# A change to a kernel

A Trainium2 kernel in raw Bass. Each change is traced through the code before it is run; then its result is given, and at the end why.

## The inputs

From the reference program:

~~~python
kernel_name = 'mk_cond_seq_d1_seqx_r4_1c38c2'
~~~

The reference program's inputs, by name, type and shape:

~~~text
x: float32 [8, 256, 256]
cond_1024: float32 [8, 256]
L0_cond_norm_g: float32 [256]
L0_cond_norm_b: float32 [256]
L0_cond_Wq: float32 [256, 256]
L0_cond_bq: float32 [256]
L0_cond_Wk: float32 [256, 256]
L0_cond_bk: float32 [256]
L0_cond_Wv: float32 [256, 256]
L0_cond_bv: float32 [256]
L0_cond_emb_W: float32 [256, 512]
L0_cond_emb_b: float32 [512]
L0_cond_sn_g: float32 [256]
L0_cond_sn_b: float32 [256]
L0_cond_out_W: float32 [256, 256]
L0_cond_out_b: float32 [256]
~~~

## The kernel

This version passes the check below. Parts that the changes do not touch are left out, as marked.

~~~python
from contextlib import ExitStack
import numpy as np
import concourse.bass as bass
from concourse import mybir
F32 = mybir.dt.float32
F32R = mybir.dt.float32r
ALU = mybir.AluOpType
ACT = mybir.ActivationFunctionType
AX = mybir.AxisListType
P = 128
HEADS = 16
EPS = 1e-5
def linear_attention_block(nc, x, cond, wq, wk, wv, emb_w, out_w, out_b, vectors, bqv, out):
    B, N, D = x.shape
    T, C = N // P, D // P
    DH = D // HEADS
    HC = P // DH
    W = DH + 1
    NC0 = HEADS * W
    LAG = 5
    assert T == 2 and C == 2 and B == 8
    ctx = ExitStack()
    with ctx:
        def sb(name, shape, dt=F32):
            return ctx.enter_context(nc.sbuf_tensor(name, shape, dt))
        def psum(name, shape):
            return ctx.enter_context(nc.psum_tensor(name, shape, F32))
        def sem(name):
            return ctx.enter_context(nc.semaphore(name))
        w_raw = {n: sb(f"w{n}_raw", [P, C, D]) for n in "qkvo"}
        w_f = {n: sb(f"w{n}_f", [P, C, D]) for n in "qkv"}
        w_hi = {n: sb(f"w{n}_hi", [P, C, D], F32R) for n in "qkvo"}
        w_lo = {n: sb(f"w{n}_lo", [P, C, D], F32R) for n in "qkvo"}
        emb_sb = sb("emb_sb", [P, C, 2 * D])
        NV = 2 * B + 14
        vec = sb("vec", [P, NV])
        at = 2 * B
        cond_v = vec[:, 0:at].rearrange("p (b c) -> p c b", c=C)
        g_v, b_v, bk_v, sng_v, snb_v = (vec[:, at + 2 * k:at + 2 * k + 2] for k in range(5))
        embb_v = vec[:, at + 10:at + 14]
        bqv_row = sb("bqv_row", [1, 2, D])
        outb_bc = sb("outb_bc", [P, D])
        gate_bc = sb("gate_bc", [P, B, D])
        ident = sb("ident", [P, P])
        ones = sb("ones", [P, P])
        inv_row = sb("inv_row", [1, P])
        head_mask = sb("head_mask", [P, HC, W])
        minus_half = sb("minus_half", [P, T])
# ... lines 49 to 75 left out
        ek_tok = sb("ek_tok", [P, T, D])
        qmax = sb("qmax", [P, T, HEADS])
        q_sh = sb("q_sh", [P, T, D])
        eq = sb("eq", [P, 2, C, N])
        v_tok = sb("v_tok", [P, T, D])
        ctx_bd = sb("ctx_bd", [P, C, HC, W])
        qrec = sb("qrec", [P, T, HEADS])
        y = sb("y", [P, 2, T, D])
        st2 = sb("st2", [P, 2, T, 6])
        mv2 = sb("mv2", [P, 2, T, 2])
        ve2 = sb("ve2", [P, 2, T])
        nm2 = sb("nm2", [P, 2, T])
        rstd2 = sb("rstd2", [P, 2, T])
        nmr2 = sb("nmr2", [P, 2, T])
        yhat = sb("yhat", [P, T, D])
        yhat_l = sb("yhat_l", [P, T, D])
        ve_l = sb("ve_l", [P, T])
        rstd_l = sb("rstd_l", [P, T])
        th = sb("th", [P, C, N])
        s_hi = sb("s_hi", [P, B, C, N], F32R)
        s_lo = sb("s_lo", [P, B, C, N], F32R)
        o_g = sb("o_g", [P, 4, T, D])
        gob = sb("gob", [P, D])
        ps_x = psum("ps_x", [P, C, N])
        ps_k = psum("ps_k", [P, C, N])
        ps_q = psum("ps_q", [P, T, D])
        ps_v = psum("ps_v", [P, T, D])
        ps_t = psum("ps_t", [P, T, D])
        ps_s = psum("ps_s", [P, C, N])
        ps_y = psum("ps_y", [P, 2, 512])
        ps_c = ps_y[:, :, NC0:NC0 + P]
        x_in = [sem(f"x{k}_in") for k in ("0", "1", "23", "rest")]
        x_part = (0, 1, 2, 2, 3, 3, 3, 3)
        w_in = {n: sem(f"w{n}_in") for n in "qkvo"}
        vec_in, row_in, gate_in, emb_in = sem("vec_in"), sem("row_in"), sem("gate_in"), sem("emb_in")
        ones_done, inv_done, half_done = sem("ones_done"), sem("inv_done"), sem("half_done")
        rec_mask_done, eps_done = sem("rec_mask_done"), sem("eps_done")
        ident_done, mask_done, den_done = sem("ident_done"), sem("mask_done"), sem("den_done")
        coef_done, bk_done = sem("coef_done"), sem("bk_done")
        u_mm = {n: sem(f"u{n}_mm") for n in "qkv"}
        w_f_done = {n: sem(f"w{n}_f_done") for n in "qkv"}
        w_hi_done = {n: sem(f"w{n}_hi_done") for n in "qkvo"}
        w_lo_done = {n: sem(f"w{n}_lo_done") for n in "qkvo"}
        tanh_c_done, silu_c_done, emb_mm = sem("tanh_c_done"), sem("silu_c_done"), sem("emb_mm")
        emb_o_done, emb_h_done, affine_done = sem("emb_o_done"), sem("emb_h_done"), sem("affine_done")
# ... lines 121 to 124 left out
        xt_hi_done, xt_lo_done = sem("xt_hi_done"), sem("xt_lo_done")
        k_mm, q_mm, v_mm = sem("k_mm"), sem("q_mm"), sem("v_mm")
        nkmax_done, ek_done, krec_done = sem("nkmax_done"), sem("ek_done"), sem("krec_done")
        ekt_mm, ek_tok_done, v_done = sem("ekt_mm"), sem("ek_tok_done"), sem("v_done")
        ctx_mm, ctx_bd_done = sem("ctx_mm"), sem("ctx_bd_done")
        qmax_done, q_sh_done, qt_mm, eq_done = sem("qmax_done"), sem("q_sh_done"), sem("qt_mm"), sem("eq_done")
        y_mm, qrec_done, y_done = sem("y_mm"), sem("qrec_done"), sem("y_done")
        ve2_pool_done = sem("ve2_pool_done")
# ... lines 133 to 145 left out
        L = B - 1
# ... lines 147 to 149 left out
            def weight(n, w):
                sp.dma_start(w_raw[n][:, :, :], w.rearrange("(c p) n -> p c n", p=P)).then_inc(w_in[n], 16)
# ... lines 152 to 154 left out
            weight("q", wq)
            sp.dma_start(x_all[:, 1, :, :], x_dram[:, 1, :, :]).then_inc(x_in[1], 16)
            sp.dma_start(emb_sb[:, :, :], emb_w.rearrange("(c p) n -> p c n", p=P)).then_inc(emb_in, 16)
            sp.wait_ge(w_in["k"], 16)
            sp.dma_start(x_all[:, 2:4, :, :], x_dram[:, 2:4, :, :]).then_inc(x_in[2], 16)
            sp.dma_start(x_all[:, 4:B, :, :], x_dram[:, 4:B, :, :]).then_inc(x_in[3], 16)
            weight("o", out_w)
            sp.dma_start(gate_bc[:, :, :].rearrange("p b d -> p (b d)"),
                         cond.rearrange("b d -> (b d)").partition_broadcast(P)).then_inc(gate_in, 16)
            sp.dma_start(outb_bc[:, :], out_b.partition_broadcast(P)).then_inc(gate_in, 16)
            for b in range(L):
                sp.wait_ge(res_done, b + 1)
                sp.dma_start(out_dram[:, b, :, :], x_all[:, b, :, :]).then_inc(stored, 16)
            sp.wait_ge(stored, 16 * L)
        def halves(bank):
            return bank.rearrange("p a n -> p (a n)").rearrange("p (a n) -> p a n", a=2)
        out_bank = {b: ps_v for b in range(L - LAG + 1)}
        out_bank.update({L - 4: ps_k, L - 3: ps_q, L - 2: halves(ps_t), L - 1: ps_k})
        ps_c_last = ps_k[:, :, 0:P]
        yt_last = (ps_x, ps_y[:, 1, :].rearrange("p (c n) -> p c n", c=C))
        out_last = (ps_v[:, 0, :], ps_y[:, 0, 0:D])
        @block.tensor
        def _(pe):
            mm = nc.tensor.matmul
            def keep_busy(n):
                for _ in range(n):
                    mm(ps_k[:, 0, 0:P], ones[:, :], ones[:, :], start=True, stop=True)
            def transpose_x(b):
                if b == 0:
                    pe.wait_ge(xhat0_done, 2)
                else:
                    pe.wait_ge(xhat_done, b)
                if b == 1:
                    pe.wait_ge(xt_lo_done, 1)
                if b >= 2:
                    pe.wait_ge(eq_done, b - 1)
                for c in range(C):
                    for t in range(T):
                        ins = nc.tensor.transpose(ps_x[:, c, t * P:(t + 1) * P],
                                                  xhat[:, t, c * P:(c + 1) * P], ident[:, :])
                ins.then_inc(xt_mm, 1)
            def row_bias(k, dst):
                mm(dst, inv_row[:, :], bqv_row[:, k, :], start=True, stop=False)
            def row_bias_k():
                for c in range(C):
                    mm(ps_t[:, 0, c * P:(c + 1) * P], bk_part[:, c:c + 1].to_broadcast([P, P]),
                       ident[:, :], start=(c == 0), stop=False)
            def row_weight(n, dst):
                pe.wait_ge(w_in[n], 16)
                for c in range(C):
                    ins = mm(dst, coef[:, c:c + 1].to_broadcast([P, P]), w_raw[n][:, c, :],
                             start=False, stop=(c == C - 1))
                ins.then_inc(u_mm[n], 1)
            def project_k0_hi():
                pe.wait_ge(xt_hi_done, 1)
                for c in range(C):
                    pe.wait_ge(w_hi_done["k"], c + 1)
                    for h in range(C):
                        mm(ps_k[:, h, :], w_hi["k"][:, c, h * P:(h + 1) * P], xt_hi[:, 0, c, :],
                           start=(c == 0 and h == 0), stop=False, skip_group_check=True)
                pe.wait_ge(xt_lo_done, 1)
                for c in range(C):
                    for h in range(C):
                        mm(ps_k[:, h, :], w_hi["k"][:, c, h * P:(h + 1) * P], xt_lo[:, 0, c, :],
                           start=False, stop=False, skip_group_check=True)
            def project_k0_lo():
                for c in range(C):
                    pe.wait_ge(w_lo_done["k"], c + 1)
                    for h in range(C):
                        ins = mm(ps_k[:, h, :], w_lo["k"][:, c, h * P:(h + 1) * P], xt_hi[:, 0, c, :],
                                 start=False, stop=(c == C - 1), skip_group_check=True)
                ins.then_inc(k_mm, 1)
            def project_k(b):
                par = b % 2
                pe.wait_ge(xt_hi_done, b + 1)
                pe.wait_ge(ek_done, 2 * b)
                pe.wait_ge(xt_lo_done, b + 1)
                for h in range(C):
                    cols = slice(h * P, (h + 1) * P)
                    for c in range(C):
                        mm(ps_k[:, h, :], w_hi["k"][:, c, cols], xt_hi[:, par, c, :], start=(c == 0), stop=False)
                        mm(ps_k[:, h, :], w_lo["k"][:, c, cols], xt_hi[:, par, c, :], start=False, stop=False)
                    for c in range(C):
                        ins = mm(ps_k[:, h, :], w_hi["k"][:, c, cols], xt_lo[:, par, c, :],
                                 start=False, stop=(c == C - 1))
                ins.then_inc(k_mm, 1)
            def project_tok(dst, hi, lo, n):
                for c in range(C):
                    mm(dst, hi(c), w_hi[n][:, c, :], start=(c == 0), stop=False)
                for c in range(C):
                    mm(dst, lo(c), w_hi[n][:, c, :], start=False, stop=False)
                for c in range(C):
                    ins = mm(dst, hi(c), w_lo[n][:, c, :], start=False, stop=(c == C - 1))
                return ins
            def project_x(dst, b, n):
                for t in range(T):
                    toks = slice(t * P, (t + 1) * P)
                    ins = project_tok(dst[:, t, :], lambda c: xt_hi[:, b % 2, c, toks],
                                      lambda c: xt_lo[:, b % 2, c, toks], n)
                return ins
            def project_v(b):
                if b == 0:
                    pe.wait_ge(w_hi_done["v"], 1)
                    pe.wait_ge(w_lo_done["v"], 1)
                if b >= 1:
                    pe.wait_ge(v_done, b)
                if b >= LAG:
                    pe.wait_ge(o_g_done, b - LAG + (1 if b < L else 0))
                project_x(ps_v, b, "v").then_inc(v_mm, 1)
            def project_q(b):
                if b == 0:
                    pe.wait_ge(w_hi_done["q"], 1)
                    pe.wait_ge(w_lo_done["q"], 1)
                if b >= 1:
                    pe.wait_ge(q_sh_done, b)
                project_x(ps_q, b, "q").then_inc(q_mm, 1)
            def transpose_ek(b):
                pe.wait_ge(ek_done, 2 * (b + 1))
                if b == 0:
                    pe.wait_ge(w_f_done["k"], 2)
                if b >= 1:
                    pe.wait_ge(ek_tok_done, b)
                for t in range(T):
                    for h in range(C):
                        ins = nc.tensor.transpose(ps_t[:, t, h * P:(h + 1) * P],
                                                  ek[:, h, t * P:(t + 1) * P], ident[:, :])
                ins.then_inc(ekt_mm, 1)
            def transpose_q(b):
                pe.wait_ge(q_sh_done, b + 1)
                if b < L:
                    pe.wait_ge(xt_lo_done, b + 2)
                else:
                    pe.wait_ge(eq_done, b)
                for h in range(C):
                    for t in range(T):
                        ins = nc.tensor.transpose(ps_x[:, h, t * P:(t + 1) * P],
                                                  q_sh[:, t, h * P:(h + 1) * P], ident[:, :])
                ins.then_inc(qt_mm, 1)
            def context(b):
                pe.wait_ge(v_done, b + 1)
                pe.wait_ge(ek_tok_done, b + 1)
                if b == 0:
                    pe.wait_ge(w_f_done["v"], 2)
                    pe.wait_ge(w_f_done["q"], 2)
                if b == L:
                    pe.wait_ge(ek_done, 2 * B)
                elif b >= 1:
                    pe.wait_ge(y_done, b)
                dst = ps_c_last if b == L else ps_c
                for h in range(C):
                    cols = slice(h * P, (h + 1) * P)
                    for t in range(T):
                        ins = mm(dst[:, h, :], ek_tok[:, t, cols], v_tok[:, t, cols],
                                 start=(t == 0), stop=(t == T - 1))
                ins.then_inc(ctx_mm, 1)
            def attend(b):
                pe.wait_ge(eq_done, b + 1)
                pe.wait_ge(ctx_bd_done, b + 1)
                if b == 0:
                    pe.wait_ge(den_done, 2)
                if b == L:
                    pe.wait_ge(y_done, L)
                for t in range(T):
                    for h in range(C):
                        ins = mm(ps_y[:, t, h * HC * W:(h + 1) * HC * W], eq[:, b % 2, h, t * P:(t + 1) * P],
                                 ctx_bd[:, h, :, :], start=True, stop=True)
                    if t == T - 1 or b == L:
                        ins.then_inc(y_mm, 1)
            def transpose_y(b):
                pe.wait_ge(yhat_done, 2 * (b + 1))
                if b == 0:
                    pe.wait_ge(emb_o_done, 1)
                else:
                    pe.wait_ge(s_lo_done, b)
                for h in range(C):
                    for t in range(T):
                        ins = nc.tensor.transpose(ps_s[:, h, t * P:(t + 1) * P],
                                                  yhat[:, t, h * P:(h + 1) * P], ident[:, :])
                ins.then_inc(yt_mm, 1)
            def project_out(b, tiles=range(T)):
                pe.wait_ge(s_hi_done, b + 1)
                pe.wait_ge(s_lo_done, b + 1)
                if b == 0:
                    pe.wait_ge(w_hi_done["o"], 1)
                    pe.wait_ge(w_lo_done["o"], 1)
                for t in tiles:
                    toks = slice(t * P, (t + 1) * P)
                    ins = project_tok(out_bank[b][:, t, :], lambda c: s_hi[:, b, c, toks],
                                      lambda c: s_lo[:, b, c, toks], "o")
                if T - 1 in tiles:
                    ins.then_inc(o_mm, 1)
            def transpose_y_last(t):
                pe.wait_ge(yhat_l_done, t + 1)
                for h in range(C):
                    ins = nc.tensor.transpose(yt_last[t][:, h, t * P:(t + 1) * P],
                                              yhat_l[:, t, h * P:(h + 1) * P], ident[:, :])
                ins.then_inc(yt_mm, 1)
            def project_out_last(t):
                pe.wait_ge(s_lo_done, L + t + 1)
                toks = slice(t * P, (t + 1) * P)
                project_tok(out_last[t], lambda c: s_hi[:, L, c, toks],
                            lambda c: s_lo[:, L, c, toks], "o").then_inc(o_mm, 1)
# ... lines 357 to 361 left out
            pe.wait_ge(coef_done, 2)
            row_weight("k", ps_t[:, 0, :])
            transpose_x(0)
            pe.wait_ge(row_in, 16)
            pe.wait_ge(inv_done, 1)
            row_bias(1, ps_y[:, 0, 0:D])
            row_weight("v", ps_y[:, 0, 0:D])
            project_k0_hi()
            row_bias(0, ps_y[:, 1, 0:D])
            row_weight("q", ps_y[:, 1, 0:D])
            project_k0_lo()
            pe.wait_ge(silu_c_done, 1)
            pe.wait_ge(emb_in, 16)
            for j in range(2 * C):
                for c in range(C):
                    ins = mm(ps_s[:, 0, j * B:(j + 1) * B], emb_sb[:, c, j * P:(j + 1) * P],
                             silu_c2[:, c, :], start=(c == 0), stop=(c == C - 1))
            ins.then_inc(emb_mm, 1)
            project_v(0)
            transpose_x(1)
            transpose_ek(0)
            project_q(0)
            context(0)
            for b in range(1, L):
                project_k(b)
                transpose_q(b - 1)
                if b < LAG:
                    project_v(b)
                else:
                    pe.wait_ge(v_done, b)
                    project_out(b - LAG)
                transpose_x(b + 1)
                if b >= 2:
                    transpose_y(b - 2)
                attend(b - 1)
                if b >= LAG:
                    project_v(b)
                transpose_ek(b)
                project_q(b)
                context(b)
            project_k(L)
            transpose_q(L - 1)
            project_q(L)
            project_v(L)
            transpose_q(L)
            transpose_ek(L)
            attend(L - 1)
            context(L)
            transpose_y(L - 2)
            attend(L)
            project_out(L - 5)
            pe.wait_ge(ctx_bd_done, B)
            project_out(L - 4)
            transpose_y(L - 1)
            pe.wait_ge(q_sh_done, B)
            project_out(L - 3)
            pe.wait_ge(eq_done, B)
            transpose_y_last(0)
            transpose_y_last(1)
            pe.wait_ge(ek_tok_done, B)
            project_out(L - 2)
            pe.wait_ge(o_g_done, L - 3)
            project_out(L - 1)
            project_out_last(0)
            project_out_last(1)
        @block.vector
        def _(dve):
            def stats_x(b):
                dve.wait_ge(x_in[x_part[b]], 16)
                for t in range(T):
                    dve.bn_stats(st1[:, b, t, :], x_all[:, b, t, :]).then_inc(st1_done, 1)
                dve.wait_ge(st1_done, 2 * (b + 1))
                for t in range(T):
                    dve.bn_aggr(mv1[:, b, t, :], st1[:, b, t, :]).then_inc(mv1_done, 1)
                if b < 1:
                    dve.wait_ge(mv1_done, 2 * (b + 1))
                    dve.tensor_scalar(ve1[:, b, :], mv1[:, b, :, 1], EPS, None, ALU.add).then_inc(ve0_done, 1)
            def split_x(b):
                dve.wait_ge(xt_hi_done, b + 1)
                if b >= 2:
                    dve.wait_ge(q_mm, b - 1)
                dve.scalar_tensor_tensor(out=xt_lo[:, b % 2, :, :], in0=ps_x[:, :, :], scalar=1.0,
                                         in1=xt_hi[:, b % 2, :, :].bitcast(F32), op0=ALU.add,
                                         op1=ALU.subtract).then_inc(xt_lo_done, 1)
            def weight_full(n, u):
                dve.wait_ge(u_mm[n], 1)
                for c in range(C):
                    dve.scalar_tensor_tensor(out=w_f[n][:, c, :], in0=w_raw[n][:, c, :], scalar=g_v[:, c:c + 1],
                                             in1=u, op0=ALU.mult, op1=ALU.add).then_inc(w_f_done[n], 1)
            def weight_lo(n):
                dve.wait_ge(w_hi_done[n], 1)
                dve.tensor_tensor(w_lo[n][:, :, :], w_f[n][:, :, :], w_hi[n][:, :, :].bitcast(F32),
                                  ALU.subtract).then_inc(w_lo_done[n], 1)
            def k_max(b):
                dve.wait_ge(k_mm, b + 1)
                dve.tensor_reduce(nkmax[:, :], ps_k[:, :, :], AX.X, ALU.max, negate=True).then_inc(nkmax_done, 1)
            def k_reciprocal(b):
                dve.wait_ge(ek_done, 2 * (b + 1))
                if b >= 1:
                    dve.wait_ge(rec_mask_done, C * b)
                dve.reciprocal(krec[:, :], ksum[:, :]).then_inc(krec_done, 1)
            def q_max(b):
                dve.wait_ge(q_mm, b + 1)
                dve.tensor_reduce(qmax[:, :, :], ps_q[:, :, :].rearrange("p t (h d) -> p t h d", d=DH),
                                  AX.X, ALU.max).then_inc(qmax_done, 1)
            def q_shift(b):
                dve.wait_ge(qmax_done, b + 1)
                if b >= 1:
                    dve.wait_ge(qt_mm, b)
                dve.tensor_tensor(q_sh[:, :, :].rearrange("p t (h d) -> p (t h) d", d=DH),
                                  ps_q[:, :, :].rearrange("p t (h d) -> p (t h) d", d=DH),
                                  qmax[:, :, :].rearrange("p t h -> p (t h)").unsqueeze(2)
                                  .to_broadcast([P, T * HEADS, DH]),
                                  ALU.subtract).then_inc(q_sh_done, 1)
            def mask_context(b):
                dve.wait_ge(ctx_mm, b + 1)
                dve.wait_ge(rec_mask_done, C * (b + 1))
                if b >= 1:
                    dve.wait_ge(y_mm, b)
                src = ps_c_last if b == L else ps_c
                dve.tensor_tensor(ctx_bd[:, :, :, 0:DH], src.rearrange("p c (j d) -> p c j d", d=DH),
                                  rec_mask[:, :, :].unsqueeze(3).to_broadcast([P, C, HC, DH]),
                                  ALU.mult).then_inc(ctx_bd_done, 1)
            def scale_y(b):
                dve.wait_ge(y_mm, b + 1)
                both = ps_y[:, :, 0:NC0].rearrange("p t (h w) -> p t h w", w=W)
                dve.reciprocal(qrec[:, :, :], both[:, :, :, DH]).then_inc(qrec_done, 1)
                dve.wait_ge(qrec_done, b + 1)
                if b >= 2:
                    dve.wait_ge(yhat_done, 2 * (b - 1))
                dve.tensor_tensor(y[:, b % 2, :, :].rearrange("p t (h d) -> p t h d", d=DH), both[:, :, :, 0:DH],
                                  qrec[:, :, :].unsqueeze(3).to_broadcast([P, T, HEADS, DH]),
                                  ALU.mult).then_inc(y_done, 1)
            def stats_y(b):
                dve.wait_ge(y_done, b + 1)
                for t in range(T):
                    dve.bn_stats(st2[:, b % 2, t, :], y[:, b % 2, t, :]).then_inc(st2_done, 1)
            def variance_y(b):
                dve.wait_ge(st2_done, 2 * (b + 1))
                if b >= 2:
                    dve.wait_ge(ve2_done, 2 * (b - 1))
                for t in range(T):
                    dve.bn_aggr(mv2[:, b % 2, t, :], st2[:, b % 2, t, :]).then_inc(mv2_done, 1)
            def silu(b):
                dve.wait_ge(u_done, 2 * (b + 1))
                dve.scalar_tensor_tensor(out=ps_s[:, :, :], in0=th[:, :, :], scalar=1.0, in1=ps_s[:, :, :],
                                         op0=ALU.add, op1=ALU.mult).then_inc(s_done, 1)
            def split_s(b):
                dve.wait_ge(s_hi_done, b + 1)
                dve.tensor_tensor(s_lo[:, b, :, :], ps_s[:, :, :], s_hi[:, b, :, :].bitcast(F32),
                                  ALU.subtract).then_inc(s_lo_done, 1)
            def gate_o(b):
                dve.wait_ge(o_mm, b + 1)
                if b >= 4:
                    dve.wait_ge(res_done, b - 3)
                dve.tensor_tensor(o_g[:, b % 4, :, :], out_bank[b][:, :, :],
                                  gate_bc[:, b, :].unsqueeze(1).to_broadcast([P, T, D]),
                                  ALU.mult).then_inc(o_g_done, 1)
            def y_last(t):
                return ps_y[:, t, 0:NC0].rearrange("p (h w) -> p h w", w=W)
            def scale_y_last(t):
                dve.wait_ge(y_mm, L + t + 1)
                dve.reciprocal(qrec[:, t, :], y_last(t)[:, :, DH]).then_inc(qrec_done, 1)
                dve.wait_ge(qrec_done, L + t + 1)
                dve.tensor_tensor(y_last(t)[:, :, 0:DH], y_last(t)[:, :, 0:DH],
                                  qrec[:, t, :].unsqueeze(2).to_broadcast([P, HEADS, DH]),
                                  ALU.mult).then_inc(y_done, 1)
                dve.wait_ge(y_done, L + t + 1)
                dve.bn_stats(st2[:, L % 2, t, :], y_last(t)[:, :, 0:DH]).then_inc(st2_done, 1)
                dve.wait_ge(st2_done, 2 * L + t + 1)
                if t == 0:
# ... lines 533 to 537 left out
            def normalise_last(t):
                dve.wait_ge(rstd_l_done, t + 1)
                dve.tensor_scalar(yhat_l[:, t, :].rearrange("p (h d) -> p h d", d=DH), y_last(t)[:, :, 0:DH],
                                  mv2[:, L % 2, t, 0:1], rstd_l[:, t:t + 1],
                                  ALU.subtract, ALU.mult).then_inc(yhat_l_done, 1)
            def split_s_last(t):
                toks = slice(t * P, (t + 1) * P)
                dve.wait_ge(s_hi_done, L + t + 1)
                dve.tensor_tensor(s_lo[:, L, :, toks], yt_last[t][:, :, toks],
                                  s_hi[:, L, :, toks].bitcast(F32), ALU.subtract).then_inc(s_lo_done, 1)
            def finish_last(t):
                dve.wait_ge(o_mm, L + t + 1)
                dve.tensor_tensor(out_last[t], out_last[t], gate_bc[:, L, :], ALU.mult).then_inc(gated_done, 1)
                dve.wait_ge(gated_done, t + 1)
                if t == 0:
                    dve.wait_ge(xres_done, B)
                dve.tensor_tensor(x_all[:, L, t, :], out_last[t], x_all[:, L, t, :],
                                  ALU.add).then_inc(last_done, 1)
# ... lines 556 to 561 left out
            for t in range(T):
                dve.tensor_scalar(xhat[:, t, :], x_all[:, 0, t, :], mv1[:, 0, t, 0:1], rstd1[:, 0, t:t + 1],
                                  ALU.subtract, ALU.mult).then_inc(xhat0_done, 1)
            weight_full("k", ps_t[:, 0, :])
            split_x(0)
            for c in range(C):
                dve.wait_ge(w_hi_done["k"], c + 1)
                dve.tensor_tensor(w_lo["k"][:, c, :], w_f["k"][:, c, :], w_hi["k"][:, c, :].bitcast(F32),
                                  ALU.subtract).then_inc(w_lo_done["k"], 1)
            weight_full("v", ps_y[:, 0, 0:D])
            stats_x(1)
            weight_full("q", ps_y[:, 1, 0:D])
            weight_lo("v")
            k_max(0)
            weight_lo("q")
            stats_x(2)
            stats_x(3)
            split_x(1)
            q_max(0)
            q_shift(0)
            k_reciprocal(0)
            dve.wait_ge(emb_mm, 1)
            dve.scalar_tensor_tensor(out=emb_o[:, :, :],
                                     in0=ps_s[:, 0, 0:2 * C * B].rearrange("p (j b) -> p j b", b=B), scalar=0.5,
                                     in1=embb_v.unsqueeze(2).to_broadcast([P, 2 * C, B]),
                                     op0=ALU.mult, op1=ALU.add).then_inc(emb_o_done, 1)
            mask_context(0)
            dve.wait_ge(emb_o_done, 1)
            dve.tensor_scalar(scale_h[:, :, :], emb_o[:, 0:C, :], 0.5, 0.5, ALU.mult, ALU.add).then_inc(emb_h_done, 1)
            for b in range(1, B):
                k_max(b)
                if b == 1:
                    dve.wait_ge(emb_h_done, 1)
                    dve.tensor_tensor(h_scale[:, :, :].rearrange("p b c -> p c b"), scale_h[:, :, :],
                                      sng_v.unsqueeze(2).to_broadcast([P, C, B]), ALU.mult).then_inc(affine_done, 1)
                    dve.tensor_tensor(shift_h[:, :, :], scale_h[:, :, :],
                                      snb_v.unsqueeze(2).to_broadcast([P, C, B]), ALU.mult).then_inc(emb_h_done, 1)
                    dve.wait_ge(emb_h_done, 2)
                    dve.scalar_tensor_tensor(out=h_bias[:, :, :].rearrange("p b c -> p c b"),
                                             in0=emb_o[:, C:2 * C, :], scalar=0.5, in1=shift_h[:, :, :],
                                             op0=ALU.mult, op1=ALU.add).then_inc(affine_done, 1)
                if b >= 3:
                    split_s(b - 3)
                if b + 3 < B:
                    stats_x(b + 3)
                if b == L:
                    break
                if b >= LAG:
                    gate_o(b - LAG)
                split_x(b + 1)
                scale_y(b - 1)
                stats_y(b - 1)
                k_reciprocal(b)
                variance_y(b - 1)
                q_max(b)
                q_shift(b)
                mask_context(b)
                if b >= 2:
                    silu(b - 2)
            q_max(L)
            q_shift(L)
            k_reciprocal(L)
            scale_y(L - 1)
            mask_context(L)
            stats_y(L - 1)
            variance_y(L - 1)
            scale_y_last(0)
            split_s(L - 2)
            scale_y_last(1)
            normalise_last(0)
            gate_o(L - 5)
            normalise_last(1)
            gate_o(L - 4)
            split_s(L - 1)
# ... lines 636 to 643 left out
        def _(act):
            def hi_x(b):
                act.wait_ge(xt_mm, b + 1)
                if b >= 2:
                    act.wait_ge(q_mm, b - 1)
                nc.scalar.activation(xt_hi[:, b % 2, :, :], ps_x[:, :, :], ACT.Identity,
                                     bias=1.0).then_inc(xt_hi_done, 1)
            def weight_hi(n):
                act.wait_ge(w_f_done[n], 2)
                nc.scalar.activation(w_hi[n][:, :, :], w_f[n][:, :, :], ACT.Identity).then_inc(w_hi_done[n], 1)
            def exp_k(b):
                act.wait_ge(nkmax_done, b + 1)
                if b >= 1:
                    act.wait_ge(ekt_mm, b)
                    act.wait_ge(krec_done, b)
                for h in range(C):
                    nc.scalar.activation(ek[:, h, :], ps_k[:, h, :], ACT.Exp, bias=nkmax[:, h:h + 1],
                                         accum_out=ksum[:, h:h + 1]).then_inc(ek_done, 1)
            def mask_rec(b):
                act.wait_ge(krec_done, b + 1)
                if b == 0:
                    act.wait_ge(mask_done, 3)
                else:
                    act.wait_ge(ctx_bd_done, b)
                for h in range(C):
                    nc.scalar.activation(rec_mask[:, h, :], head_mask[:, :, 0], ACT.Identity,
                                         scale=krec[:, h:h + 1]).then_inc(rec_mask_done, 1)
            def moments_x(b):
                act.wait_ge(mv1_done, 2 * (b + 1))
                nc.scalar.activation(ve1[:, b, :], mv1[:, b, :, 1], ACT.Identity, bias=eps_c[:, :]).then_inc(ve1_done, 1)
                nc.scalar.activation(nm1[:, b, :], mv1[:, b, :, 0], ACT.Identity, scale=-1.0).then_inc(ve1_done, 1)
            def moments_y(b):
                act.wait_ge(mv2_done, 2 * (b + 1))
                if b >= 2:
                    act.wait_ge(nmr2_done, b - 1)
                nc.scalar.activation(ve2[:, b % 2, :], mv2[:, b % 2, :, 1], ACT.Identity,
                                     bias=eps_c[:, :]).then_inc(ve2_done, 1)
                nc.scalar.activation(nm2[:, b % 2, :], mv2[:, b % 2, :, 0], ACT.Identity,
                                     scale=-1.0).then_inc(ve2_done, 1)
            def copy_v(b):
                act.wait_ge(v_mm, b + 1)
                if b >= 1:
                    act.wait_ge(ctx_mm, b)
                nc.scalar.activation(v_tok[:, :, :], ps_v[:, :, :], ACT.Identity).then_inc(v_done, 1)
            def copy_ek(b):
                act.wait_ge(ekt_mm, b + 1)
                if b >= 1:
                    act.wait_ge(ctx_mm, b)
                nc.scalar.activation(ek_tok[:, :, :], ps_t[:, :, :], ACT.Identity).then_inc(ek_tok_done, 1)
            def exp_q(b):
                act.wait_ge(qt_mm, b + 1)
                if b >= 2:
                    act.wait_ge(y_mm, b - 1)
                nc.scalar.activation(eq[:, b % 2, :, :], ps_x[:, :, :], ACT.Exp).then_inc(eq_done, 1)
            def tanh_h(b):
                act.wait_ge(yt_mm, b + 1)
                if b == 0:
                    act.wait_ge(affine_done, 2)
                else:
                    act.wait_ge(s_done, b)
                for h in range(C):
                    nc.scalar.activation(th[:, h, :], ps_s[:, h, :], ACT.Tanh, scale=h_scale[:, b, h:h + 1],
                                         bias=h_bias[:, b, h:h + 1]).then_inc(th_done, 1)
            def half_h(b):
                act.wait_ge(th_done, 2 * (b + 1))
                for h in range(C):
                    nc.scalar.activation(ps_s[:, h, :], ps_s[:, h, :], ACT.Identity, scale=h_scale[:, b, h:h + 1],
                                         bias=h_bias[:, b, h:h + 1]).then_inc(u_done, 1)
            def hi_s(b):
                act.wait_ge(s_done, b + 1)
                nc.scalar.activation(s_hi[:, b, :, :], ps_s[:, :, :], ACT.Identity).then_inc(s_hi_done, 1)
            def silu_h(bank, b, h):
                nc.scalar.activation(bank, bank, ACT.Silu, scale=h_full[:, b - (L - 2), h:h + 1],
                                     bias=h_full_bias[:, b - (L - 2), h:h + 1]).then_inc(silu_done, 1)
            def silu_whole(b):
                act.wait_ge(yt_mm, b + 1)
                for h in range(C):
                    silu_h(ps_s[:, h, :], b, h)
                act.wait_ge(silu_done, C * (b - (L - 2) + 1))
                nc.scalar.activation(s_hi[:, b, :, :], ps_s[:, :, :], ACT.Identity).then_inc(s_hi_done, 1)
            def silu_last(t):
                toks = slice(t * P, (t + 1) * P)
                act.wait_ge(yt_mm, L + t + 1)
                for h in range(C):
                    silu_h(yt_last[t][:, h, toks], L, h)
                act.wait_ge(silu_done, C * (2 + t + 1))
                nc.scalar.activation(s_hi[:, L, :, toks], yt_last[t][:, :, toks], ACT.Identity).then_inc(s_hi_done, 1)
# ... lines 731 to 735 left out
            for c in range(C):
                act.wait_ge(w_f_done["k"], c + 1)
                nc.scalar.activation(w_hi["k"][:, c, :], w_f["k"][:, c, :], ACT.Identity).then_inc(w_hi_done["k"], 1)
                if c == 0:
                    hi_x(0)
# ... lines 741 to 746 left out
            hi_x(1)
            copy_ek(0)
            moments_x(2)
            moments_x(3)
            act.wait_ge(w_in["o"], 16)
            nc.scalar.activation(w_hi["o"][:, :, :], w_raw["o"][:, :, :], ACT.Identity).then_inc(w_hi_done["o"], 1)
            mask_rec(0)
            for b in range(1, L):
                if b >= 3:
                    hi_s(b - 3)
                exp_q(b - 1)
                exp_k(b)
                hi_x(b + 1)
                if b + 3 < B:
                    moments_x(b + 3)
                if b >= 2:
                    tanh_h(b - 2)
                copy_v(b)
                copy_ek(b)
                mask_rec(b)
                moments_y(b - 1)
                if b >= 2:
                    half_h(b - 2)
                if b == 2:
                    act.wait_ge(affine_done, 2)
                    nc.scalar.activation(h_full[:, :, :], h_scale[:, L - 2:B, :], ACT.Identity,
                                         scale=2.0).then_inc(full_done, 1)
                    nc.scalar.activation(h_full_bias[:, :, :], h_bias[:, L - 2:B, :], ACT.Identity,
                                         scale=2.0).then_inc(full_done, 1)
            hi_s(L - 3)
            exp_q(L - 1)
            exp_k(L)
            copy_v(L)
            exp_q(L)
            copy_ek(L)
            mask_rec(L)
            nc.scalar.preload_act_table(ACT.Silu)
            act.wait_ge(full_done, 2)
            silu_whole(L - 2)
            silu_whole(L - 1)
            silu_last(0)
            silu_last(1)
            for t in range(T):
                act.wait_ge(last_done, t + 1)
                act.dma_start(out_dram[:, L, t, :], x_all[:, L, t, :]).then_inc(last_stored, 16)
            act.wait_ge(last_stored, 16 * T)
        @block.gpsimd
        def _(pool):
            def power_x(b):
                if b == 0:
                    pool.wait_ge(ve0_done, 1)
                else:
                    pool.wait_ge(ve1_done, 2 * b)
                nc.gpsimd.tensor_tensor(rstd1[:, b, :], ve1[:, b, :], minus_half[:, :], ALU.pow).then_inc(rstd1_done, 1)
                if b >= 1:
                    pool.wait_ge(rstd1_done, b + 1)
                    nc.gpsimd.tensor_tensor(nmr1[:, b, :], nm1[:, b, :], rstd1[:, b, :],
                                            ALU.mult).then_inc(nmr1_done, 1)
            def normalise_x(b):
                pool.wait_ge(nmr1_done, b)
                pool.wait_ge(xt_mm, b)
                for t in range(T):
                    ins = nc.gpsimd.tensor_scalar(xhat[:, t, :], x_all[:, b, t, :], rstd1[:, b, t:t + 1],
                                                  nmr1[:, b, t:t + 1], ALU.mult, ALU.add)
                ins.then_inc(xhat_done, 1)
            def power_y(b):
                if b < L - 1:
                    pool.wait_ge(ve2_done, 2 * (b + 1))
                else:
                    pool.wait_ge(mv2_done, 2 * (b + 1))
                    nc.gpsimd.tensor_scalar(ve2[:, b % 2, :], mv2[:, b % 2, :, 1], EPS, None,
# ... lines 818 to 828 left out
            def normalise_y(b):
                pool.wait_ge(nmr2_done, b + 1)
                if b >= 1:
                    pool.wait_ge(yt_mm, b)
                for t in range(T):
                    nc.gpsimd.tensor_scalar(yhat[:, t, :], y[:, b % 2, t, :], rstd2[:, b % 2, t:t + 1],
                                            nmr2[:, b % 2, t:t + 1], ALU.mult, ALU.add).then_inc(yhat_done, 1)
            def residual(b):
                if b == 0:
                    pool.wait_ge(xhat0_done, 2)
                else:
                    pool.wait_ge(xhat_done, b)
                    pool.wait_ge(xres_done, b)
                nc.gpsimd.tensor_tensor(gob[:, :], gate_bc[:, b, :], outb_bc[:, :], ALU.mult).then_inc(gob_done, 1)
                pool.wait_ge(gob_done, b + 1)
                nc.gpsimd.tensor_tensor(x_all[:, b, :, :], x_all[:, b, :, :],
                                        gob[:, :].unsqueeze(1).to_broadcast([P, T, D]),
                                        ALU.add).then_inc(xres_done, 1)
            def add_residual(b):
                pool.wait_ge(o_g_done, b + 1)
                pool.wait_ge(xres_done, b + 1)
                nc.gpsimd.tensor_tensor(x_all[:, b, :, :], o_g[:, b % 4, :, :], x_all[:, b, :, :],
                                        ALU.add).then_inc(res_done, 1)
# ... lines 852 to 861 left out
            pool.wait_ge(mask_done, 1)
            for n, (sign, base) in enumerate(((1, 0), (-1, DH - 1))):
                nc.gpsimd.affine_select(out=head_mask[:, :, :], in_=head_mask[:, :, :], compare_op=ALU.is_ge,
                                        fill=0.0, base=base, pattern=[[-sign * DH, HC], [0, W]],
# ... lines 866 to 874 left out
            for h in range(C):
                nc.gpsimd.tensor_copy(ctx_bd[:, h, :, DH:W], head_mask[:, :, DH:W]).then_inc(den_done, 1)
            power_x(1)
            normalise_x(1)
            power_x(2)
            normalise_x(2)
            power_x(3)
            pool.wait_ge(w_hi_done["o"], 1)
            nc.gpsimd.tensor_tensor(w_lo["o"][:, :, :], w_raw["o"][:, :, :], w_hi["o"][:, :, :].bitcast(F32),
                                    ALU.subtract).then_inc(w_lo_done["o"], 1)
            for b in range(1, L):
                if b + 2 < B:
# ... lines 887 to 906 left out
def kernel(**inputs):
# ... lines 908 to 915 left out
    for name in ("x", "cond_1024", "Wq", "Wk", "Wv", "emb_W", "out_W", "out_b", "vectors", "bqv"):
        arrays[f"in_{name}"] = a[name]
        args.append(nc.dram_tensor(f"in_{name}", a[name].shape, mybir.dt.from_np(a[name].dtype),
                                   kind="ExternalInput").ap())
    args.append(nc.dram_tensor("out_0", a["x"].shape, F32, kind="ExternalOutput").ap())
# ... lines 921 to 924 left out
~~~

## The check

Each version is built for the chip and then run in the instruction-level simulator with its race detector on. The run must end, and the outputs must be finite and agree with the reference within bounds. A version can fail by a data race, a semaphore race, a deadlock, NaN or inf, wrong values, a read of memory that it has not written, or a refusal by the build. The simulator fills memory that was never written with NaN and refuses most reads of bytes that still belong to an earlier tile.

## Change 1, to the kernel above

~~~diff
--- before.py
+++ after.py
@@ -29,8 +29,11 @@
             return ctx.enter_context(nc.semaphore(name))
         w_raw = {n: sb(f"w{n}_raw", [P, C, D]) for n in "qkvo"}
         w_f = {n: sb(f"w{n}_f", [P, C, D]) for n in "qkv"}
-        w_hi = {n: sb(f"w{n}_hi", [P, C, D], F32R) for n in "qkvo"}
-        w_lo = {n: sb(f"w{n}_lo", [P, C, D], F32R) for n in "qkvo"}
+        w_hi = {n: sb(f"w{n}_hi", [P, C, D], F32R) for n in "ko"}
+        w_lo = {n: sb(f"w{n}_lo", [P, C, D], F32R) for n in "ko"}
+        for parts, side in ((w_hi, "hi"), (w_lo, "lo")):
+            parts["qv"] = sb(f"wqv_{side}", [P, C, 2 * D], F32R)
+            parts["q"], parts["v"] = parts["qv"][:, :, 0:D], parts["qv"][:, :, D:2 * D]
         emb_sb = sb("emb_sb", [P, C, 2 * D])
         NV = 2 * B + 14
         vec = sb("vec", [P, NV])
@@ -98,10 +101,10 @@
         gob = sb("gob", [P, D])
         ps_x = psum("ps_x", [P, C, N])
         ps_k = psum("ps_k", [P, C, N])
-        ps_q = psum("ps_q", [P, T, D])
-        ps_v = psum("ps_v", [P, T, D])
         ps_t = psum("ps_t", [P, T, D])
         ps_s = psum("ps_s", [P, C, N])
+        ps_qv = psum("ps_qv", [P, T, 2 * D])
+        ps_q, ps_v = ps_qv[:, :, 0:D], ps_qv[:, :, D:2 * D]
         ps_y = psum("ps_y", [P, 2, 512])
         ps_c = ps_y[:, :, NC0:NC0 + P]
         x_in = [sem(f"x{k}_in") for k in ("0", "1", "23", "rest")]
@@ -167,9 +170,10 @@
                 sp.dma_start(out_dram[:, b, :, :], x_all[:, b, :, :]).then_inc(stored, 16)
             sp.wait_ge(stored, 16 * L)
         def halves(bank):
-            return bank.rearrange("p a n -> p (a n)").rearrange("p (a n) -> p a n", a=2)
-        out_bank = {b: ps_v for b in range(L - LAG + 1)}
-        out_bank.update({L - 4: ps_k, L - 3: ps_q, L - 2: halves(ps_t), L - 1: ps_k})
+            bank = bank if len(bank.shape) == 2 else bank.rearrange("p a n -> p (a n)")
+            return bank.rearrange("p (a n) -> p a n", a=2)
+        out_bank = {b: halves(ps_qv[:, 0, :]) for b in range(L - LAG + 1)}
+        out_bank.update({L - 4: ps_k, L - 3: halves(ps_qv[:, 1, :]), L - 2: halves(ps_t), L - 1: ps_k})
         ps_c_last = ps_k[:, :, 0:P]
         yt_last = (ps_x, ps_y[:, 1, :].rearrange("p (c n) -> p c n", c=C))
         out_last = (ps_v[:, 0, :], ps_y[:, 0, 0:D])
@@ -252,22 +256,21 @@
                     ins = project_tok(dst[:, t, :], lambda c: xt_hi[:, b % 2, c, toks],
                                       lambda c: xt_lo[:, b % 2, c, toks], n)
                 return ins
-            def project_v(b):
-                if b == 0:
-                    pe.wait_ge(w_hi_done["v"], 1)
-                    pe.wait_ge(w_lo_done["v"], 1)
-                if b >= 1:
-                    pe.wait_ge(v_done, b)
+            def project_v0():
+                pe.wait_ge(w_hi_done["v"], 1)
+                pe.wait_ge(w_lo_done["v"], 1)
+                project_x(ps_v, 0, "v").then_inc(v_mm, 1)
+            def project_q0():
+                pe.wait_ge(w_hi_done["q"], 1)
+                pe.wait_ge(w_lo_done["q"], 1)
+                pe.wait_ge(v_done, 1)
+                project_x(ps_q, 0, "q").then_inc(q_mm, 1)
+            def project_qv(b):
+                pe.wait_ge(v_done, b)
+                pe.wait_ge(q_sh_done, b)
                 if b >= LAG:
                     pe.wait_ge(o_g_done, b - LAG + (1 if b < L else 0))
-                project_x(ps_v, b, "v").then_inc(v_mm, 1)
-            def project_q(b):
-                if b == 0:
-                    pe.wait_ge(w_hi_done["q"], 1)
-                    pe.wait_ge(w_lo_done["q"], 1)
-                if b >= 1:
-                    pe.wait_ge(q_sh_done, b)
-                project_x(ps_q, b, "q").then_inc(q_mm, 1)
+                project_x(ps_qv, b, "qv").then_inc(q_mm, 1)
             def transpose_ek(b):
                 pe.wait_ge(ek_done, 2 * (b + 1))
                 if b == 0:
@@ -377,37 +380,32 @@
                     ins = mm(ps_s[:, 0, j * B:(j + 1) * B], emb_sb[:, c, j * P:(j + 1) * P],
                              silu_c2[:, c, :], start=(c == 0), stop=(c == C - 1))
             ins.then_inc(emb_mm, 1)
-            project_v(0)
+            project_v0()
             transpose_x(1)
             transpose_ek(0)
-            project_q(0)
-            context(0)
+            project_q0()
             for b in range(1, L):
                 project_k(b)
+                context(b - 1)
                 transpose_q(b - 1)
-                if b < LAG:
-                    project_v(b)
-                else:
+                if b >= LAG:
                     pe.wait_ge(v_done, b)
                     project_out(b - LAG)
+                if b >= 2:
+                    transpose_y(b - 2)
                 transpose_x(b + 1)
-                if b >= 2:
-                    transpose_y(b - 2)
                 attend(b - 1)
-                if b >= LAG:
-                    project_v(b)
+                project_qv(b)
                 transpose_ek(b)
-                project_q(b)
-                context(b)
             project_k(L)
+            context(L - 1)
             transpose_q(L - 1)
-            project_q(L)
-            project_v(L)
+            project_qv(L)
+            attend(L - 1)
+            transpose_ek(L)
+            transpose_y(L - 2)
             transpose_q(L)
-            transpose_ek(L)
-            attend(L - 1)
             context(L)
-            transpose_y(L - 2)
             attend(L)
             project_out(L - 5)
             pe.wait_ge(ctx_bd_done, B)
@@ -462,16 +460,16 @@
                 dve.reciprocal(krec[:, :], ksum[:, :]).then_inc(krec_done, 1)
             def q_max(b):
                 dve.wait_ge(q_mm, b + 1)
+                dve.wait_ge(v_done, b + 1)
                 dve.tensor_reduce(qmax[:, :, :], ps_q[:, :, :].rearrange("p t (h d) -> p t h d", d=DH),
                                   AX.X, ALU.max).then_inc(qmax_done, 1)
             def q_shift(b):
                 dve.wait_ge(qmax_done, b + 1)
                 if b >= 1:
                     dve.wait_ge(qt_mm, b)
-                dve.tensor_tensor(q_sh[:, :, :].rearrange("p t (h d) -> p (t h) d", d=DH),
-                                  ps_q[:, :, :].rearrange("p t (h d) -> p (t h) d", d=DH),
-                                  qmax[:, :, :].rearrange("p t h -> p (t h)").unsqueeze(2)
-                                  .to_broadcast([P, T * HEADS, DH]),
+                dve.tensor_tensor(q_sh[:, :, :].rearrange("p t (h d) -> p t h d", d=DH),
+                                  ps_q[:, :, :].rearrange("p t (h d) -> p t h d", d=DH),
+                                  qmax[:, :, :].unsqueeze(3).to_broadcast([P, T, HEADS, DH]),
                                   ALU.subtract).then_inc(q_sh_done, 1)
             def mask_context(b):
                 dve.wait_ge(ctx_mm, b + 1)
@@ -585,7 +583,6 @@
                                      in0=ps_s[:, 0, 0:2 * C * B].rearrange("p (j b) -> p j b", b=B), scalar=0.5,
                                      in1=embb_v.unsqueeze(2).to_broadcast([P, 2 * C, B]),
                                      op0=ALU.mult, op1=ALU.add).then_inc(emb_o_done, 1)
-            mask_context(0)
             dve.wait_ge(emb_o_done, 1)
             dve.tensor_scalar(scale_h[:, :, :], emb_o[:, 0:C, :], 0.5, 0.5, ALU.mult, ALU.add).then_inc(emb_h_done, 1)
             for b in range(1, B):
@@ -602,6 +599,7 @@
                                              op0=ALU.mult, op1=ALU.add).then_inc(affine_done, 1)
                 if b >= 3:
                     split_s(b - 3)
+                mask_context(b - 1)
                 if b + 3 < B:
                     stats_x(b + 3)
                 if b == L:
@@ -613,11 +611,10 @@
                 stats_y(b - 1)
                 k_reciprocal(b)
                 variance_y(b - 1)
+                if b >= 2:
+                    silu(b - 2)
                 q_max(b)
                 q_shift(b)
-                mask_context(b)
-                if b >= 2:
-                    silu(b - 2)
             q_max(L)
             q_shift(L)
             k_reciprocal(L)
@@ -681,8 +678,10 @@
                 nc.scalar.activation(nm2[:, b % 2, :], mv2[:, b % 2, :, 0], ACT.Identity,
                                      scale=-1.0).then_inc(ve2_done, 1)
             def copy_v(b):
-                act.wait_ge(v_mm, b + 1)
-                if b >= 1:
+                if b == 0:
+                    act.wait_ge(v_mm, 1)
+                else:
+                    act.wait_ge(q_mm, b + 1)
                     act.wait_ge(ctx_mm, b)
                 nc.scalar.activation(v_tok[:, :, :], ps_v[:, :, :], ACT.Identity).then_inc(v_done, 1)
             def copy_ek(b):
@@ -761,12 +760,11 @@
                     moments_x(b + 3)
                 if b >= 2:
                     tanh_h(b - 2)
+                    half_h(b - 2)
+                moments_y(b - 1)
                 copy_v(b)
                 copy_ek(b)
                 mask_rec(b)
-                moments_y(b - 1)
-                if b >= 2:
-                    half_h(b - 2)
                 if b == 2:
                     act.wait_ge(affine_done, 2)
                     nc.scalar.activation(h_full[:, :, :], h_scale[:, L - 2:B, :], ACT.Identity,
@@ -777,8 +775,8 @@
             exp_q(L - 1)
             exp_k(L)
             copy_v(L)
+            copy_ek(L)
             exp_q(L)
-            copy_ek(L)
             mask_rec(L)
             nc.scalar.preload_act_table(ACT.Silu)
             act.wait_ge(full_done, 2)
~~~

### Trace

1. Hunks, with B=8, L=7, LAG=5, D=256, T=C=2.
   - Weights: the `q` and `v` hi/lo parts become column halves of `wqv_hi`/`wqv_lo` [P,2,512].
   - PSUM: `ps_q` and `ps_v` become column halves of `ps_qv` [P,2,512].
   - `halves`/`out_bank`: batches 0-2 use `ps_qv[:,0,:]`, batch 4 uses `ps_qv[:,1,:]`; `out_last[0]` moves with `ps_v`.
   - PE helpers: `project_v0`, `project_q0`, `project_qv`; `v_mm` now gets one increment in all.
   - PE order: `context(b-1)` moves into trip b, `transpose_y` goes ahead of `transpose_x`, and the tail is reordered.
   - DVE: `q_max` gains a `v_done` wait, `q_shift` has 4-dim operands, `mask_context(b-1)` moves to trip b, `silu` moves before `q_max`.
   - ACT: `copy_v` waits on `q_mm`; `half_h`, `moments_y` and the tail's `copy_ek` move.

2. Space. SBUF bytes are unchanged: two 512-column tensors replace four 256-column ones. PSUM: `ps_x`, `ps_k`, `ps_t`, `ps_s` take 2 KiB each, `ps_qv` 4 KiB, `ps_y` 4 KiB, so 16 KiB. `ps_qv` starts at byte 8192, hence `ps_qv[:,t,:]` is exactly one bank.

3. Is the fused matmul legal? `project_tok(dst[:, t, :], ..., "qv")` writes 512 fp32, one bank, and streams `w_hi["qv"][:, c, :]`, 512 columns. The Trainium skill's TensorE page gives 128×512 as the moving limit for all dtypes, and the output fits its one-bank rule. The columns are q then v, matching `ps_q` then `ps_v`.

4. Who writes the `qv` weights? `weight_hi`/`weight_lo` write `w_hi["q"]`, `w_hi["v"]` and the lo parts, which are views of the same tensors. `project_v0` and `project_q0` wait for all four semaphores, and `project_qv(1)` is later on PE. The views are sliced again as `vec`'s views already are.

5. Does q's first start flag damage v in the shared bank? `project_v0` fills columns 256-511 of both banks. `project_q0` starts with `first_mm`, which clears the bits of the whole bank, but `pe.wait_ge(v_done, 1)` places it after `copy_v(0)`. By then the v sum is finished and read. From trip 1, one group covers all 512 columns. Within each bank the three pairs of matmuls run start to stop before the other bank begins.

6. Bank collisions in `ps_qv`. ACT's `copy_v(b)` and DVE's `q_max(b)` both read both banks.
   - `dve.wait_ge(v_done, b + 1)` orders `q_max` after the copy, and `q_shift` follows `qmax_done`.
   - PE re-enters in `project_qv(b+1)` only after `v_done` and `q_sh_done` both reach b+1.

   The PSUM page's bank-by-quadrant rule is met by completion semaphores.

7. Does `project_out` overwrite live q? At b=5 it writes bank 0, which held q and v of batch 4. `transpose_q(4)`, just ahead, waits `q_sh_done >= 5`, and `pe.wait_ge(v_done, b)` gives 5. `gate_o(0)` then reads the bank, and `project_qv(5)` waits `o_g_done >= 1`. Trip 6 needs 2. `project_qv(7)` needs 2 again, covering batch 1.
   In the tail, `transpose_q(7)` has waited `q_sh_done` 8 and `context(7)` `v_done` 8, before `project_out(2)` into bank 0. `project_out(4)` takes bank 1. `project_out_last(0)` returns to bank 0 after `o_g_done >= 4`, past `gate_o(2)`.
   `halves` gives [P,2,256] in one bank; t=1's start clears bits, not t=0's finished data.

8. Operand shapes. `q_shift` uses [P,2,16,16] on all three operands, with one PSUM input; the T step is 512 in PSUM. `scale_y` has the same number of dims on a two-bank source. `q_max` reduces the last of three free dims. `copy_v` reads two banks at [P,2,256], and the advanced page says one instruction may read several banks.

9. First trip, as a cycle hunt.
   - PE: `project_k(1)` needs `xt_lo_done` 2; `context(0)` needs `v_done` 1 and `ek_tok_done` 1; `transpose_q(0)` needs `q_sh_done` 1. `transpose_x(2)` needs `eq_done` 1, `attend(0)` needs `ctx_bd_done` 1, and `project_qv(1)` then raises `q_mm` to 2.
   - DVE: `split_x(1)`, `q_max(0)`, `q_shift(0)`, `k_reciprocal(0)` precede `k_max(1)` and `mask_context(0)`; the latter needs `ctx_mm` 1 and `rec_mask_done` 2. Then `scale_y(0)`, `variance_y(0)`, and `q_max(1)` needing `q_mm` 2 and `v_done` 2.
   - ACT: `exp_q(0)`, `exp_k(1)`, `hi_x(2)`, `moments_y(0)`, then `copy_v(1)` needing `q_mm` 2 and `ctx_mm` 1.

   `moments_y(0)` needs `variance_y(0)`, which is ahead of `q_max(1)` on DVE. No cycle.
   Where `copy_v(0)` sits in ACT's opening is left out; its `v_mm` 1 needs nothing after it on PE.

10. Middle trip b=3. `transpose_y(1)` needs `s_lo_done` 1, from `split_s(0)`, which is ahead of `mask_context(2)` on DVE and needs only `hi_s(0)`. `tanh_h(1)`/`half_h(1)` need `yt_mm` 2 and come before `copy_v(3)`; `silu(1)` needs `u_done` 4 before `q_max(3)`. `project_qv(3)` needs neither. `transpose_y(1)` also needs `yhat_done` 4; Pool's loop order is left out. The shown `normalise_y(1)` needs `nmr2_done` 2 and `yt_mm` 1, and `moments_y(1)` belongs to trip 2. Nothing printed ties it to trip 3's `transpose_x(4)`.

11. Reuse after the context shift. `ctx_bd`: `mask_context(m)` waits `y_mm >= m`. `ps_c`: `context(m)` waits `y_done >= m`, which follows `attend(m-1)` and hence `mask_context(m-1)`. `attend(m)` waits `ctx_bd_done` m+1, so PE does not write `ps_y` under DVE's read. `ek_tok` and `v_tok` are rewritten after `ctx_mm >= b`; `rec_mask` after `ctx_bd_done >= b`. `xt_hi`/`xt_lo` reuse waits `q_mm >= b-1`, which now covers both projections.

12. Tail. `project_qv(7)` gives `q_mm` 8; `attend(6)` needs `ctx_bd_done` 7, produced at DVE trip 7 before its break. `transpose_ek(7)` needs `ek_done` 16 from `exp_k(7)`. `transpose_y(5)` needs `s_lo_done` 5, also DVE trip 7. ACT runs `copy_v(7)`, `copy_ek(7)`, `exp_q(7)`: `q_mm` 8, `ekt_mm` 8, `qt_mm` 8 arise in that PE order. `q_shift(7)` needs `v_done` 8 and `qt_mm` 7, then releases `transpose_q(7)`. `mask_rec(7)` needs `krec_done` 8; DVE gets there without waiting for `context(7)`. The old `copy_ek` position after `exp_q(7)` would have been harmless to this chain too.

13. Semaphores. `v_mm` is met only by `project_v0`; every other count raised by compute instructions keeps one producer per value in queue order.

14. Weighing: no fault is found in the printed lines. The riskiest new access is `project_out(0)` into bank 0 shared by q and v; `transpose_q(4)`'s `q_sh_done` wait with `pe.wait_ge(v_done, b)` closes it. Pool's unseen loop order against the earlier `transpose_y` is the remaining doubt. The forecast is that the version should pass.

Verdict before the run: it passes the check (chance of passing: 84 in 100).

### Result

The version passed the check.

## Why change 1 passed

A near version failed with a data race:

~~~text
PsumBankConflict: PSUM bank conflict (core 0): Activation READ(ps_qv) and the earlier PE WRITE(ps_qv) both use PSUM bank 4, partitions 0-31, and nothing orders them: the earlier instruction is PE instruction #67 and engine Activation is only synchronized with PE instructions through #53.
Prior Instruction I-173 :  PE Matmult out=[dt.float32@ps_qv_set:[[1024, 128], [1, 256]]] in=[dt.float32r@wqv_lo_set+512:[[1024, 128], [1, 256]], dt.float32r@xt_hi_set+256:[[1024, 128], [1, 128]]] start_tensor_calc=False stop_tensor_calc=True tile_size=(128, 128) tile_position=(0, 0) 
[cut]
~~~

From that version to this one:

~~~diff
--- before.py
+++ after.py
@@ -171,7 +171,8 @@
             sp.wait_ge(stored, 16 * L)
         def halves(bank):
-            return bank.rearrange("p a n -> p (a n)").rearrange("p (a n) -> p a n", a=2)
-        out_bank = {b: ps_v for b in range(L - LAG + 1)}
-        out_bank.update({L - 4: ps_k, L - 3: ps_q, L - 2: halves(ps_t), L - 1: ps_k})
+            bank = bank if len(bank.shape) == 2 else bank.rearrange("p a n -> p (a n)")
+            return bank.rearrange("p (a n) -> p a n", a=2)
+        out_bank = {b: halves(ps_qv[:, 0, :]) for b in range(L - LAG + 1)}
+        out_bank.update({L - 4: ps_k, L - 3: halves(ps_qv[:, 1, :]), L - 2: halves(ps_t), L - 1: ps_k})
         ps_c_last = ps_k[:, :, 0:P]
         yt_last = (ps_x, ps_y[:, 1, :].rearrange("p (c n) -> p c n", c=C))
@@ -263,4 +264,5 @@
                 pe.wait_ge(w_hi_done["q"], 1)
                 pe.wait_ge(w_lo_done["q"], 1)
+                pe.wait_ge(v_done, 1)
                 project_x(ps_q, 0, "q").then_inc(q_mm, 1)
             def project_qv(b):
@@ -385,18 +387,18 @@
             for b in range(1, L):
                 project_k(b)
+                context(b - 1)
                 transpose_q(b - 1)
-                context(b - 1)
                 if b >= LAG:
                     pe.wait_ge(v_done, b)
                     project_out(b - LAG)
+                if b >= 2:
+                    transpose_y(b - 2)
                 transpose_x(b + 1)
-                if b >= 2:
-                    transpose_y(b - 2)
                 attend(b - 1)
                 project_qv(b)
                 transpose_ek(b)
             project_k(L)
+            context(L - 1)
             transpose_q(L - 1)
-            context(L - 1)
             project_qv(L)
             attend(L - 1)
@@ -459,4 +461,5 @@
             def q_max(b):
                 dve.wait_ge(q_mm, b + 1)
+                dve.wait_ge(v_done, b + 1)
                 dve.tensor_reduce(qmax[:, :, :], ps_q[:, :, :].rearrange("p t (h d) -> p t h d", d=DH),
                                   AX.X, ALU.max).then_inc(qmax_done, 1)
~~~

The rule is in the message and on the PSUM skill page: PE writing and ScalarE reading one bank and quadrant must be ordered, even at disjoint columns. Change 1 puts q and v side by side. `ps_x`, `ps_k`, `ps_t` and `ps_s` fill banks 0 to 3, so `ps_qv[:, 0, :]` is bank 4, holding q in columns 0-255 and v in 256-511.

The place where the near version breaks is the opening before PE's loop, where v and q of batch 0 are still projected separately. `copy_v(0)` reads `ps_v` while PE can go on to `project_q0`. In this version `pe.wait_ge(v_done, 1)` holds PE until that copy completes.

The near version lacked the line, and its run reports Activation READ(ps_qv) against PE WRITE(ps_qv) in bank 4. The printed Matmult I-173 writes 256 columns at offset 0 from `wqv_lo_set+512` and `xt_hi_set+256`, with the stop flag set. That is the c=1 low-weight product of `project_q0` at t=0; the reader is likely `copy_v(0)`.

The near version also lacked `dve.wait_ge(v_done, b + 1)` in `q_max`, which keeps DVE's read of q behind ACT's read of v. No run shows that pair failing alone. In the original kernel `ps_q` and `ps_v` were separate one-bank tensors, so neither wait was needed.

On a chip. No chip run of this version is shown, and a pass in the simulator leaves that open.

The trace in hindsight. Steps 5 and 6 decided it. Step 5 quotes `pe.wait_ge(v_done, 1)` and places `project_q0` after `copy_v(0)`, though it asks about the start flag rather than the bank conflict that the near version hit. Step 6 treats collisions and closes ACT against DVE with the `q_max` wait, without returning to `project_q0`. Step 9 left ACT's opening unseen and step 10 left Pool's loop order unseen; the pass settles in the simulator that neither deadlocks. Step 14 ranked `project_out(0)` as the riskiest access, while the near run shows `project_q0`, ahead of the loop, as one that did fail.

To carry over. When two PSUM tensors are merged so that they share a bank, list every pair of engines touching either half, openings ahead of a loop with their own helper functions included, and find a completion wait for each pair even where the columns are disjoint.
